# A change to a kernel

A Trainium2 kernel in Tile for eight cores. Each change is traced through the code before it is run; then its result is given, and at the end why.

## The inputs

From the reference program:

~~~python
kernel_name = 'mk_adaln_d1_jaxref_r4_ef538e'
~~~

The reference program's inputs, by name, type and shape, before any split over the cores:

~~~text
L0_attn_hidden_states: bfloat16 [4, 1024, 512]
L0_attn_Wq: bfloat16 [512, 512]
L0_attn_Wk: bfloat16 [512, 512]
L0_attn_Wv: bfloat16 [512, 512]
L0_attn_Wo: bfloat16 [512, 512]
L0_attn_bank_weights: bfloat16 [16, 4]
L0_attn_memories: bfloat16 [4, 16, 32, 32]
L0_attn_memory_norms: bfloat16 [4, 16, 32]
L0_ffn_w_gate: bfloat16 [512, 2048]
L0_ffn_w_up: bfloat16 [512, 2048]
L0_ffn_w_down: bfloat16 [2048, 512]
L0_c: bfloat16 [4, 512]
L0_wmod: bfloat16 [512, 3072]
~~~

## The kernel

This version passes the check below.

~~~python
from concourse import mybir, bass
from concourse.masks import make_identity
from concourse.libnrt import (
    TRN2_NUM_CORES_PER_NODE as NODE,
    PhysicalAddress,
    get_dma_mask_from_physical,
    logical_to_physical_core_id,
)
ET = mybir.EngineType
AF = mybir.ActivationFunctionType
OP = mybir.AluOpType
BF = mybir.dt.bfloat16
F32 = mybir.dt.float32
U16 = mybir.dt.uint16
AX = mybir.AxisListType.X
G = 256
TT = G // 128
NG = 512 // G
def input_shard_spec():
    return {
        "L0_attn_hidden_states": (("core_a", "core_b"), "hbm", None),
        "L0_c": (("core_a", "core_b"), None),
    }
def kernel(tc, ins, outs):
    nc = tc.nc
    V, S, T, P, D = nc.vector, nc.scalar, nc.tensor, nc.gpsimd, nc.sync
    x = ins["L0_attn_hidden_states"]
    out = outs[0][:, :, :].flatten().rearrange("(r p t f) -> r p t f", r=8, p=128, t=4)
    with (
        tc.sbuf_pool(name="const", bufs=1) as cp,
        tc.sbuf_pool(name="work", bufs=2) as wp,
        tc.psum_pool(name="ps", bufs=1) as pp,
    ):
        xs = cp.tile([128, 4, 512], BF, name="xs")
        xv = x[0].rearrange("(p t) f -> p t f", t=4)
        for g in range(NG):
            D.dma_start(out=xs[:, g * TT:(g + 1) * TT], in_=xv[:, g * TT:(g + 1) * TT])
        c4 = cp.tile([4, 128], BF, name="c4")
        D.dma_start(out=c4[:], in_=ins["L0_c"][0].rearrange("(k p) -> k p", p=128))
        mn = cp.tile([64, 32], BF, name="mn")
        P.dma_start(out=mn[:], in_=ins["L0_attn_memory_norms"][:, :, :].rearrange("n h d -> (n h) d"))
        bw = cp.tile([64, 4], BF, name="bw")
        for n in range(4):
            P.dma_start(out=bw[16 * n:16 * n + 16, :], in_=ins["L0_attn_bank_weights"][:, :])
        wq = cp.tile([128, 4, 512], BF, name="wq")
        D.dma_start(out=wq[:], in_=ins["L0_attn_Wq"][:, :].rearrange("(o p) i -> p o i", p=128))
        wmod = cp.tile([128, 4, 3072], BF, name="wmod")
        wmv = ins["L0_wmod"][:, :].rearrange("(k p) f -> p k f", p=128)
        D.dma_start(out=wmod[:, :, 0:1024], in_=wmv[:, :, 0:1024])
        mbd = cp.tile([128, 4, 4, 128], BF, name="mbd")
        P.memset(mbd[:], 0.0)
        memv = ins["L0_attn_memories"][:, :, :, :].rearrange("n (b h) d e -> h d b n e", h=4)
        for h in range(4):
            for b in range(4):
                D.dma_start(out=mbd[32 * h:32 * h + 32, b, :, 32 * h:32 * h + 32], in_=memv[h, :, b])
        wo = cp.tile([128, 4, 512], BF, name="wo")
        D.dma_start(out=wmod[:, :, 1024:1536], in_=wmv[:, :, 1024:1536])
        D.dma_start(out=wo[:], in_=ins["L0_attn_Wo"][:, :].rearrange("(o p) i -> p o i", p=128))
        D.dma_start(out=wmod[:, :, 1536:3072], in_=wmv[:, :, 1536:3072])
        wg = cp.tile([128, 4, 2048], BF, name="wg")
        wu = cp.tile([128, 4, 2048], BF, name="wu")
        wd = cp.tile([128, 4, 4, 512], BF, name="wd")
        for b in range(4):
            for w, nm in ((wg, "L0_ffn_w_gate"), (wu, "L0_ffn_w_up")):
                D.dma_start(out=w[:, :, 512 * b:512 * b + 512],
                            in_=ins[nm][:, :].rearrange("(k p) f -> p k f", p=128)[:, :, 512 * b:512 * b + 512])
        for b in range(4):
            D.dma_start(out=wd[:, b], in_=ins["L0_ffn_w_down"][512 * b:512 * b + 512, :].rearrange("(p j) f -> p j f", j=4))
        ident = cp.tile([128, 128], BF, name="ident")
        make_identity(nc, ident[:])
        sel = cp.tile([64, 16, 4, 32], BF, name="sel")
        V.tensor_copy(sel[:], ident[0:64, 0:64].rearrange("p (q h) -> p q h", h=4).unsqueeze(3).to_broadcast([64, 16, 4, 32]))
        ones = cp.tile([128, 128], BF, name="ones")
        V.memset(ones[:], 1.0)
        epsl = cp.tile([128, 1], F32, name="epsl")
        V.memset(epsl[:], 1e-5)
        cps = pp.tile([128, 4], BF, name="cps", tag="m", bufs=2)
        T.transpose(cps[:], c4[:], ident[0:4, 0:4])
        ce = cp.tile([128, 4], F32, name="ce")
        V.tensor_scalar(ce[:], cps[:], -80.0, None, OP.max)
        S.activation(ce[:], ce[:], AF.Exp, scale=-1.0)
        V.tensor_scalar(ce[:], ce[:], 1.0, None, OP.add)
        V.reciprocal(ce[:], ce[:])
        sc = cp.tile([128, 4], BF, name="sc")
        V.tensor_mul(sc[:], ce[:], cps[:])
        scb = cp.tile([128, 4, 128], BF, name="scb")
        for k in range(4):
            V.tensor_scalar(scb[:, k], ones[:], sc[:, k:k + 1], None, OP.mult)
        mod = cp.tile([128, 20], F32, name="mod")
        def modcols(lo, n):
            ps = pp.tile([128, n], F32, name="mps", tag="m", bufs=2)
            for m in range(n):
                for k in range(4):
                    T.matmul(ps[:, m:m + 1], wmod[:, k, (lo + m) * 128:(lo + m + 1) * 128], sc[:, k:k + 1], start=(k == 0), stop=(k == 3))
            V.tensor_copy(mod[:, lo:lo + n], ps[:])
        modcols(0, 8)
        V.tensor_scalar(mod[:, 4:8], mod[:, 4:8], 1.0, None, OP.add)
        wqT = cp.tile([128, 4, 512], BF, name="wqT")
        for i in range(4):
            ps = pp.tile([128, 4, 128], BF, name="tps", tag="m", bufs=2)
            for o in range(4):
                T.transpose(ps[:, o], wq[:, o, 128 * i:128 * i + 128], ident[:])
            V.tensor_copy(wqT[:, i], ps[:].rearrange("p a b -> p (a b)"))
        m16 = cp.tile([64, 4], F32, name="m16")
        V.tensor_reduce(m16[:], ident[0:64, 0:64].rearrange("p (n h) -> p n h", h=16), axis=AX, op=OP.add)
        m4 = cp.tile([64, 4], F32, name="m4")
        V.tensor_reduce(m4[:], ident[0:64, 0:64].rearrange("p (q h) -> p h q", h=4), axis=AX, op=OP.add)
        bmx = cp.tile([64, 1], F32, name="bmx")
        V.reduce_max(bmx[:], bw[:], axis=AX)
        bex = cp.tile([64, 4], F32, name="bex")
        V.tensor_scalar(bex[:], bw[:], bmx[:], None, OP.subtract)
        S.activation(bex[:], bex[:], AF.Exp)
        bsm = cp.tile([64, 1], F32, name="bsm")
        V.reduce_sum(bsm[:], bex[:], axis=AX)
        V.reciprocal(bsm[:], bsm[:])
        V.tensor_mul(bex[:], bex[:], m16[:])
        wact = cp.tile([64, 1], F32, name="wact")
        V.reduce_sum(wact[:], bex[:], axis=AX)
        V.tensor_mul(wact[:], wact[:], bsm[:])
        rs = cp.tile([64, 1], F32, name="rs")
        V.reduce_sum(rs[:], mn[:], axis=AX)
        g64 = cp.tile([64, 4, 16], F32, name="g64")
        V.tensor_copy(g64[:], m16[:].unsqueeze(2).to_broadcast([64, 4, 16]))
        aps = pp.tile([64, 1], F32, name="aps", tag="m", bufs=2)
        T.matmul(aps[:], g64[:].rearrange("p n h -> p (n h)"), rs[:], start=True, stop=True)
        act = cp.tile([64, 1], F32, name="act")
        V.tensor_scalar(act[:], aps[:], 1e-6, None, OP.is_ge)
        V.tensor_mul(wact[:], wact[:], act[:])
        mnr = cp.tile([64, 4, 32], BF, name="mnr")
        for h in range(4):
            V.tensor_scalar(mnr[:, h], mn[:], m4[:, h:h + 1], None, OP.mult)
        nps = pp.tile([128, 64], BF, name="nps", tag="m", bufs=2)
        T.transpose(nps[:], mnr[:].rearrange("p h d -> p (h d)"), ident[0:64, 0:64])
        nw = cp.tile([128, 4, 4, 4, 4], BF, name="nw")
        V.memset(nw[:], 0.0)
        for b in range(4):
            V.tensor_copy(nw[:, b, :, b, :], nps[:].rearrange("p (n b h) -> p n b h", n=4, b=4)[:, :, b, :])
        def norm_T(src, hT, add, mul):
            mv = wp.tile([128, TT, 2], F32, name="mv")
            for t in range(TT):
                st = wp.tile([128, 6], F32, name="st")
                V.bn_stats(st[:], src[t])
                V.bn_aggr(mv[:, t], st[:])
            rstd = wp.tile([128, TT], F32, name="rstd")
            S.activation(rstd[:], mv[:, :, 1], AF.Ln, bias=epsl[:])
            S.activation(rstd[:], rstd[:], AF.Exp, scale=-0.5)
            ps = pp.tile([128, 4, G], BF, name="hps", tag="m", bufs=2)
            for t in range(TT):
                xn = wp.tile([128, 512], BF, name="xn")
                V.tensor_scalar(xn[:], src[t], mv[:, t, 0:1], rstd[:, t:t + 1], OP.subtract, OP.mult)
                for k in range(4):
                    T.transpose(ps[:, k, 128 * t:128 * t + 128], xn[:, 128 * k:128 * k + 128], ident[:])
            for k in range(4):
                if k % 2:
                    S.activation(hT[:, k], ps[:, k], AF.Identity, bias=mod[:, add + k:add + k + 1], scale=mod[:, mul + k:mul + k + 1])
                else:
                    V.tensor_scalar(hT[:, k], ps[:, k], mod[:, mul + k:mul + k + 1], mod[:, add + k:add + k + 1], OP.mult, OP.add)
        x1 = cp.tile([128, 4, 512], BF, name="x1")
        woT = cp.tile([128, 4, 512], BF, name="woT")
        def prep_wo():
            modcols(8, 4)
            ga = mod[:, 8:12]
            s2 = cp.tile([128, 4], F32, name="s2")
            a2 = cp.tile([128, 4], F32, name="a2")
            V.tensor_scalar(s2[:], ga, 0.0, 0.5, OP.is_ge, OP.subtract)
            V.scalar_tensor_tensor(a2[:], ga, -1.0, ga, OP.mult, OP.max)
            V.scalar_tensor_tensor(ga, a2[:], 0.25, s2[:], OP.max, OP.mult)
            for o in range(4):
                V.tensor_scalar(wo[:, o], wo[:, o], mod[:, 8 + o:9 + o], 2.0, OP.mult, OP.mult)
            for i in range(4):
                ps = pp.tile([128, 4, 128], BF, name="tps", tag="m", bufs=2)
                for o in range(4):
                    T.transpose(ps[:, o], wo[:, o, 128 * i:128 * i + 128], ident[:])
                S.copy(woT[:, i], ps[:].rearrange("p a b -> p (a b)"))
        def attn_a(g):
            hT = wp.tile([128, 4, G], BF, name="hT")
            norm_T([xs[:, g * TT + t] for t in range(TT)], hT, 0, 4)
            sg = wp.tile([128, 4, G], BF, name="sg")
            for o2 in range(2):
                ps = pp.tile([128, 2, G], F32, name="qps", tag="a", bufs=4)
                for o in range(2):
                    for k in range(4):
                        T.matmul(ps[:, o], wqT[:, k, (2 * o2 + o) * 128:(2 * o2 + o + 1) * 128], hT[:, k], start=(k == 0), stop=(k == 3))
                r = wp.tile([128, 2, G], F32, name="r")
                S.activation(r[:], ps[:], AF.Relu, scale=-1.0)
                e = wp.tile([128, 2, G], BF, name="e")
                S.activation(e[:], r[:], AF.Exp, scale=-1.0)
                V.scalar_tensor_tensor(sg[:, 2 * o2:2 * o2 + 2], ps[:], 0.0, e[:], OP.max, OP.add)
            nm = pp.tile([64, G], F32, name="nm", tag="m", bufs=2)
            for b in range(4):
                T.matmul(nm[:], nw[:, b].rearrange("p n b h -> p (n b h)"), sg[:, b], start=(b == 0), stop=(b == 3))
            rc = wp.tile([64, G], F32, name="rc")
            V.tensor_scalar(rc[:], nm[:], 1e-6, None, OP.max)
            S.activation(rc[:], rc[:], AF.Ln)
            S.activation(rc[:], rc[:], AF.Exp, scale=-1.0)
            rb = wp.tile([64, G], BF, name="rb")
            V.tensor_scalar(rb[:], rc[:], wact[:], None, OP.mult)
            return sg, rb
        def attn_b(g, sg, rb):
            cmb = wp.tile([128, 4, G], BF, name="cmb")
            for b in range(4):
                cps_ = pp.tile([128, G], F32, name="cmps", tag="m", bufs=2)
                for n2 in range(2):
                    R = pp.tile([128, 2, G], F32, name="R", tag="a", bufs=4)
                    for n in range(2):
                        T.matmul(R[:, n], sel[:, (2 * n2 + n) * 4 + b].rearrange("p h d -> p (h d)"), rb[:], start=True, stop=True)
                    s = wp.tile([128, 2, G], BF, name="s")
                    V.tensor_tensor(s[:], R[:], sg[:, b].unsqueeze(1).to_broadcast([128, 2, G]), OP.mult)
                    for n in range(2):
                        T.matmul(cps_[:], mbd[:, b, 2 * n2 + n], s[:, n], start=(n2 == 0 and n == 0), stop=(n2 == 1 and n == 1))
                S.copy(cmb[:, b], cps_[:])
            for t in range(TT):
                ps = pp.tile([128, 512], F32, name="ops", tag="a", bufs=4)
                for b in range(4):
                    T.matmul(ps[:], cmb[:, b, 128 * t:128 * t + 128], woT[:, b], start=(b == 0), stop=(b == 3))
                V.tensor_tensor(x1[:, g * TT + t], ps[:], xs[:, g * TT + t], OP.add)
            h2 = wp.tile([128, 4, G], BF, name="h2")
            norm_T([x1[:, g * TT + t] for t in range(TT)], h2, 12, 16)
            return h2
        gbb = cp.tile([128, 512], F32, name="gbb")
        def prep_gb():
            gps = pp.tile([128, 512], F32, name="gps", tag="m", bufs=2)
            for k in range(4):
                T.matmul(gps[:], scb[:, k], wmod[:, k, 2560:3072], start=(k == 0), stop=(k == 3))
            s2 = wp.tile([128, 512], F32, name="sgb", tag="r")
            a2 = wp.tile([128, 512], F32, name="agb", tag="r")
            V.tensor_copy(gbb[:], gps[:])
            V.tensor_scalar(s2[:], gbb[:], 0.0, 0.5, OP.is_ge, OP.subtract)
            V.scalar_tensor_tensor(a2[:], gbb[:], -1.0, gbb[:], OP.mult, OP.max)
            V.scalar_tensor_tensor(gbb[:], a2[:], 0.25, s2[:], OP.max, OP.mult)
        def gate_up(b, h2):
            h = wp.tile([128, 4, G], BF, name="h", bufs=3)
            for j2 in range(2):
                gp = pp.tile([128, 2, G], F32, name="gp", tag="a", bufs=4)
                up = pp.tile([128, 2, G], F32, name="up", tag="a", bufs=4)
                for ps, w in ((gp, wg), (up, wu)):
                    for j in range(2):
                        for k in range(4):
                            wv = w[:, k, 512 * b:512 * b + 512].rearrange("p (m j) -> p j m", j=4)
                            T.matmul(ps[:, j], wv[:, 2 * j2 + j], h2[:, k], start=(k == 0), stop=(k == 3))
                sl = wp.tile([128, 2, G], BF, name="sl")
                S.activation(sl[:], gp[:], AF.Silu)
                uc = wp.tile([128, 2, G], BF, name="uc")
                S.copy(uc[:], up[:])
                V.tensor_tensor(h[:, 2 * j2:2 * j2 + 2], sl[:], uc[:], OP.mult)
            a = wp.tile([128, 4, G], BF, name="a")
            V.tensor_scalar(a[:].bitcast(U16), h[:].bitcast(U16), 0x7FFF, None, OP.bitwise_and)
            ev, od = a[:].rearrange("p (m j) g -> p j m g", j=2)[:, 0], a[:].rearrange("p (m j) g -> p j m g", j=2)[:, 1]
            c = wp.tile([128, 2, G], BF, name="c")
            n = wp.tile([128, 2, G], BF, name="n")
            V.tensor_tensor(c[:], ev, od, OP.is_ge)
            V.tensor_tensor(n[:], ev, od, OP.is_lt)
            f = wp.tile([128, 2, G], BF, name="f")
            V.tensor_tensor(f[:], a[:, 0:2], a[:, 2:4], OP.is_ge)
            q = wp.tile([128, 2, G], BF, name="q")
            V.tensor_tensor(q[:, 0], a[:, 0], a[:, 3], OP.is_ge)
            V.tensor_tensor(q[:, 1], a[:, 1], a[:, 2], OP.is_ge)
            k4 = wp.tile([128, 4, G], BF, name="k4")
            V.tensor_tensor(k4[:, 0:2], f[:], q[:], OP.add)
            V.tensor_tensor(k4[:, 2], f[:, 0], q[:, 1], OP.add)
            V.tensor_tensor(k4[:, 3], f[:, 1], q[:, 0], OP.add)
            V.tensor_tensor(k4[:, 0], k4[:, 0], c[:, 0], OP.add)
            V.tensor_tensor(k4[:, 1], k4[:, 1], n[:, 0], OP.add)
            V.tensor_tensor(k4[:, 2], k4[:, 2], n[:, 1], OP.add)
            V.tensor_tensor(k4[:, 3], k4[:, 3], c[:, 1], OP.add)
            hs = wp.tile([128, 4, G], BF, name="hs", bufs=3)
            V.scalar_tensor_tensor(hs[:, 0:2], k4[:, 0:2], 2.0, h[:, 0:2], OP.is_ge, OP.mult)
            V.scalar_tensor_tensor(hs[:, 2:4], k4[:, 2:4], 1.0, h[:, 2:4], OP.is_le, OP.mult)
            return hs
        outs_sb = cp.tile([128, 4, 512], BF, name="outs_sb")
        def down(b, hs, acc):
            for t in range(TT):
                for j in range(4):
                    T.matmul(acc[t][:], hs[:, j, 128 * t:128 * t + 128], wd[:, b, j], start=(b == 0 and j == 0), stop=(b == 3 and j == 3))
        def finish(g, acc):
            for t in range(TT):
                y = wp.tile([128, 512], BF, name="y")
                V.scalar_tensor_tensor(y[:], acc[t][:], 2.0, gbb[:], OP.mult, OP.mult)
                V.tensor_tensor(outs_sb[:, g * TT + t], y[:], x1[:, g * TT + t], OP.add)
        ab = [attn_a(g) for g in range(NG)]
        prep_wo()
        modcols(12, 8)
        V.tensor_scalar(mod[:, 16:20], mod[:, 16:20], 1.0, None, OP.add)
        prep_gb()
        h2s = [attn_b(g, *ab[g]) for g in range(NG)]
        for g in range(NG):
            acc = [pp.tile([128, 512], F32, name=f"acc{t}", tag="acc", bufs=2) for t in range(TT)]
            prev = None
            for b in range(4):
                hs = gate_up(b, h2s[g])
                if prev is not None:
                    down(b - 1, prev, acc)
                prev = hs
            down(3, prev, acc)
            finish(g, acc)
        every = cp.tile([128, 7, 4, 512], BF, name="every")
        with tc.collective(replica_groups=[list(range(8))], shared_outs=[every[:]], sems=4) as cc:
            for arm in tc.SwitchCoreId([ET.Pool, ET.SP], n=4 * NODE):
                rank = arm.logical % 8
                dst = logical_to_physical_core_id(arm.logical - rank, arm.node_id_4, trn_type="TRN2")
                if rank == 0:
                    cc.wait_entry_barrier(synchronizes=[every[:]])
                    for t in range(4):
                        D.dma_start(out=out[0, :, t], in_=outs_sb[:, t])
                        cc.wait_inc(cc.sems[t], 7 * 8, acquire=[every[:, :, t]])
                        D.dma_start(out=out[1:8, :, t].rearrange("r p f -> p r f"), in_=every[:, :, t])
                else:
                    mask = get_dma_mask_from_physical(arm.pa.phys, dst)
                    mask = sum(1 << e for e in [e for e in range(16) if mask >> e & 1][:8])
                    pa = PhysicalAddress.from_phys(dst)
                    for t in range(4):
                        cc.remote_dma(every[:, rank - 1, t], outs_sb[:, t], remote_sem=cc.sems[t],
                                      pid=pa.pnc, routing_id=pa.rid, dma_engine_mask=mask)
~~~

## The check

Each version is built for the chip and then run in the instruction-level simulator with its race detector on. The run must end, and the outputs must be finite and agree with the reference within bounds. A version can fail by a data race, a semaphore race, a deadlock, NaN or inf, wrong values, a read of memory that it has not written, or a refusal by the build. The simulator fills memory that was never written with NaN and refuses most reads of bytes that still belong to an earlier tile. Tile gives a tile its slot at its first write; tiles of one tag take their slots in the order in which the code first writes them, while other ready work may be reordered; a deadlock over slots is found when the kernel is built.

## Change 1, to the kernel above

~~~diff
--- before.py
+++ after.py
@@ -13,13 +13,11 @@
 F32 = mybir.dt.float32
 U16 = mybir.dt.uint16
 AX = mybir.AxisListType.X
-G = 256
-TT = G // 128
-NG = 512 // G
+ALL = ("core_a", "core_b", "hbm")
 def input_shard_spec():
     return {
         "L0_attn_hidden_states": (("core_a", "core_b"), "hbm", None),
-        "L0_c": (("core_a", "core_b"), None),
+        "L0_wmod": (None, ALL),
     }
 def kernel(tc, ins, outs):
     nc = tc.nc
@@ -31,268 +29,289 @@
         tc.sbuf_pool(name="work", bufs=2) as wp,
         tc.psum_pool(name="ps", bufs=1) as pp,
     ):
+        c16 = cp.tile([16, 128], BF, name="c16")
+        D.dma_start(out=c16[:], in_=ins["L0_c"][:, :].rearrange("b (k p) -> (b k) p", p=128))
+        wmod = cp.tile([128, 4, 384], BF, name="wmod")
+        D.dma_start(out=wmod[:], in_=ins["L0_wmod"][:, :].rearrange("(k p) f -> p k f", p=128))
         xs = cp.tile([128, 4, 512], BF, name="xs")
         xv = x[0].rearrange("(p t) f -> p t f", t=4)
-        for g in range(NG):
-            D.dma_start(out=xs[:, g * TT:(g + 1) * TT], in_=xv[:, g * TT:(g + 1) * TT])
-        c4 = cp.tile([4, 128], BF, name="c4")
-        D.dma_start(out=c4[:], in_=ins["L0_c"][0].rearrange("(k p) -> k p", p=128))
+        D.dma_start(out=xs[:, 0], in_=xv[:, 0])
+        bw = cp.tile([16, 4], BF, name="bw")
+        S.dma_start(out=bw[:], in_=ins["L0_attn_bank_weights"][:, :])
         mn = cp.tile([64, 32], BF, name="mn")
-        P.dma_start(out=mn[:], in_=ins["L0_attn_memory_norms"][:, :, :].rearrange("n h d -> (n h) d"))
-        bw = cp.tile([64, 4], BF, name="bw")
-        for n in range(4):
-            P.dma_start(out=bw[16 * n:16 * n + 16, :], in_=ins["L0_attn_bank_weights"][:, :])
+        S.dma_start(out=mn[:], in_=ins["L0_attn_memory_norms"][:, :, :].rearrange("n h d -> (n h) d"))
         wq = cp.tile([128, 4, 512], BF, name="wq")
         D.dma_start(out=wq[:], in_=ins["L0_attn_Wq"][:, :].rearrange("(o p) i -> p o i", p=128))
-        wmod = cp.tile([128, 4, 3072], BF, name="wmod")
-        wmv = ins["L0_wmod"][:, :].rearrange("(k p) f -> p k f", p=128)
-        D.dma_start(out=wmod[:, :, 0:1024], in_=wmv[:, :, 0:1024])
-        mbd = cp.tile([128, 4, 4, 128], BF, name="mbd")
-        P.memset(mbd[:], 0.0)
-        memv = ins["L0_attn_memories"][:, :, :, :].rearrange("n (b h) d e -> h d b n e", h=4)
-        for h in range(4):
-            for b in range(4):
-                D.dma_start(out=mbd[32 * h:32 * h + 32, b, :, 32 * h:32 * h + 32], in_=memv[h, :, b])
+        D.dma_start(out=xs[:, 1:4], in_=xv[:, 1:4])
+        mem = cp.tile([128, 4, 4, 32], BF, name="mem")
+        D.dma_start(out=mem[:], in_=ins["L0_attn_memories"][:, :, :, :].rearrange("n (b h) d e -> (h d) n b e", b=4))
         wo = cp.tile([128, 4, 512], BF, name="wo")
-        D.dma_start(out=wmod[:, :, 1024:1536], in_=wmv[:, :, 1024:1536])
         D.dma_start(out=wo[:], in_=ins["L0_attn_Wo"][:, :].rearrange("(o p) i -> p o i", p=128))
-        D.dma_start(out=wmod[:, :, 1536:3072], in_=wmv[:, :, 1536:3072])
         wg = cp.tile([128, 4, 2048], BF, name="wg")
         wu = cp.tile([128, 4, 2048], BF, name="wu")
         wd = cp.tile([128, 4, 4, 512], BF, name="wd")
-        for b in range(4):
+        def load_gu(b):
             for w, nm in ((wg, "L0_ffn_w_gate"), (wu, "L0_ffn_w_up")):
                 D.dma_start(out=w[:, :, 512 * b:512 * b + 512],
                             in_=ins[nm][:, :].rearrange("(k p) f -> p k f", p=128)[:, :, 512 * b:512 * b + 512])
-        for b in range(4):
+        def load_d(b):
             D.dma_start(out=wd[:, b], in_=ins["L0_ffn_w_down"][512 * b:512 * b + 512, :].rearrange("(p j) f -> p j f", j=4))
+        load_gu(0)
+        load_gu(1)
+        load_d(0)
+        load_d(1)
+        load_gu(2)
+        load_gu(3)
+        load_d(2)
+        load_d(3)
         ident = cp.tile([128, 128], BF, name="ident")
         make_identity(nc, ident[:])
+        ones = cp.tile([128, 128], F32, name="ones")
+        V.memset(ones[:], 1.0)
+        mhalf = cp.tile([128, 1], F32, name="mhalf")
+        V.memset(mhalf[:], -0.5)
+        tt = cp.tile([128, 1], F32, name="tt")
+        S.activation(tt[:], ones[:, 0:1], AF.Exp)
+        cps = pp.tile([128, 16], BF, name="cps", tag="m", bufs=3)
+        T.transpose(cps[:], c16[:], ident[0:16, 0:16])
+        th = cp.tile([128, 16], F32, name="th")
+        S.activation(th[:], cps[:], AF.Tanh, scale=0.5)
+        sc = cp.tile([128, 4, 4], BF, name="sc")
+        V.scalar_tensor_tensor(sc[:].rearrange("p b k -> p (b k)"), th[:], 1.0, cps[:], OP.add, OP.mult)
+        mps = pp.tile([128, 3, 4], F32, name="mps", tag="m", bufs=3)
+        for i in range(3):
+            for k in range(4):
+                T.matmul(mps[:, i], wmod[:, k, 128 * i:128 * i + 128], sc[:, :, k], start=(k == 0), stop=(k == 3))
+        msrc = cp.tile([128, 8, 3], F32, name="msrc")
+        V.tensor_scalar(msrc[:].rearrange("p (b z) i -> p b z i", z=2),
+                        mps[:].rearrange("p i b -> p b i").unsqueeze(2).to_broadcast([128, 4, 2, 3]), 0.5, None, OP.mult)
+        mdst = cp.tile([128, 8, 3], F32, name="mdst")
+        with tc.collective(replica_groups=[list(range(8))], shared_outs=[mdst[:]], sems=1) as cc:
+            inc = cc.remote_dma_broadcast_einops(mdst[:], msrc[:], remote_sem=cc.sems[0], rearrange="R p S f -> S p R f")
+            cc.wait_inc(cc.sems[0], inc, acquire=[mdst[:]])
+        mod = cp.tile([128, 24], F32, name="mod")
+        V.tensor_copy(mod[:], mdst[:].rearrange("p r i -> p (r i)"))
+        m6 = mod[:].rearrange("p (a z k) -> p a z k", z=3, k=4)
+        V.tensor_scalar(m6[:, :, 1], mdst[:].rearrange("p r i -> p (r i)").rearrange("p (a z k) -> p a z k", z=3, k=4)[:, :, 1], 1.0, None, OP.add)
+        mnr = cp.tile([64, 4, 32], BF, name="mnr")
+        m4 = cp.tile([16, 4], BF, name="m4")
+        m16 = cp.tile([64, 4], F32, name="m16")
         sel = cp.tile([64, 16, 4, 32], BF, name="sel")
+        sel2 = cp.tile([16, 4, 32], BF, name="sel2")
+        m4f = cp.tile([64, 4], F32, name="m4f")
+        V.tensor_reduce(m16[:], ident[0:64, 0:64].rearrange("p (n h) -> p n h", h=16), axis=AX, op=OP.add)
+        V.tensor_reduce(m4f[:], ident[0:64, 0:64].rearrange("p (q h) -> p h q", h=4), axis=AX, op=OP.add)
+        V.tensor_copy(m4[:], m4f[0:16, :])
+        V.tensor_copy(sel2[:], m4[:].unsqueeze(2).to_broadcast([16, 4, 32]))
         V.tensor_copy(sel[:], ident[0:64, 0:64].rearrange("p (q h) -> p q h", h=4).unsqueeze(3).to_broadcast([64, 16, 4, 32]))
-        ones = cp.tile([128, 128], BF, name="ones")
-        V.memset(ones[:], 1.0)
-        epsl = cp.tile([128, 1], F32, name="epsl")
-        V.memset(epsl[:], 1e-5)
-        cps = pp.tile([128, 4], BF, name="cps", tag="m", bufs=2)
-        T.transpose(cps[:], c4[:], ident[0:4, 0:4])
-        ce = cp.tile([128, 4], F32, name="ce")
-        V.tensor_scalar(ce[:], cps[:], -80.0, None, OP.max)
-        S.activation(ce[:], ce[:], AF.Exp, scale=-1.0)
-        V.tensor_scalar(ce[:], ce[:], 1.0, None, OP.add)
-        V.reciprocal(ce[:], ce[:])
-        sc = cp.tile([128, 4], BF, name="sc")
-        V.tensor_mul(sc[:], ce[:], cps[:])
-        scb = cp.tile([128, 4, 128], BF, name="scb")
-        for k in range(4):
-            V.tensor_scalar(scb[:, k], ones[:], sc[:, k:k + 1], None, OP.mult)
-        mod = cp.tile([128, 20], F32, name="mod")
-        def modcols(lo, n):
-            ps = pp.tile([128, n], F32, name="mps", tag="m", bufs=2)
-            for m in range(n):
-                for k in range(4):
-                    T.matmul(ps[:, m:m + 1], wmod[:, k, (lo + m) * 128:(lo + m + 1) * 128], sc[:, k:k + 1], start=(k == 0), stop=(k == 3))
-            V.tensor_copy(mod[:, lo:lo + n], ps[:])
-        modcols(0, 8)
-        V.tensor_scalar(mod[:, 4:8], mod[:, 4:8], 1.0, None, OP.add)
+        def norm_T(src, a, act_k):
+            st = wp.tile([128, 6], F32, name="st")
+            V.bn_stats(st[:], src)
+            mv = wp.tile([128, 2], F32, name="mv")
+            V.bn_aggr(mv[:], st[:])
+            rstd = wp.tile([128, 1], F32, name="rstd")
+            V.tensor_scalar(rstd[:], mv[:, 1:2], 1e-5, None, OP.add)
+            P.tensor_tensor(rstd[:], rstd[:], mhalf[:], OP.pow)
+            xn = wp.tile([128, 512], BF, name="xn")
+            V.tensor_scalar(xn[:], src, mv[:, 0:1], rstd[:], OP.subtract, OP.mult)
+            ps = pp.tile([128, 4, 128], BF, name="hps", tag="m", bufs=3)
+            for k in range(4):
+                T.transpose(ps[:, k], xn[:, 128 * k:128 * k + 128], ident[:])
+            hT = wp.tile([128, 4, 128], BF, name="hT", bufs=3)
+            for k in range(4):
+                sh, scl = mod[:, 12 * a + k:12 * a + k + 1], mod[:, 12 * a + 4 + k:12 * a + 5 + k]
+                if k in act_k:
+                    S.activation(hT[:, k], ps[:, k], AF.Identity, bias=sh, scale=scl)
+                else:
+                    V.tensor_scalar(hT[:, k], ps[:, k], scl, sh, OP.mult, OP.add)
+            return hT
         wqT = cp.tile([128, 4, 512], BF, name="wqT")
-        for i in range(4):
-            ps = pp.tile([128, 4, 128], BF, name="tps", tag="m", bufs=2)
+        def prep_wq():
+            for i in range(4):
+                ps = pp.tile([128, 4, 128], BF, name="tps", tag="a", bufs=4)
+                for o in range(4):
+                    T.transpose(ps[:, o], wq[:, o, 128 * i:128 * i + 128], ident[:])
+                (S.copy if i % 2 else V.tensor_copy)(wqT[:, i], ps[:].rearrange("p a b -> p (a b)"))
+        nw = cp.tile([128, 4, 4, 4, 4], BF, name="nw")
+        mbd = cp.tile([128, 4, 4, 4, 32], BF, name="mbd")
+        def prep_norms():
+            P.memset(nw[:], 0.0)
+            for h in range(4):
+                V.tensor_scalar(mnr[:, h], mn[:], m4f[:, h:h + 1], None, OP.mult)
+            nps = pp.tile([128, 64], BF, name="nps", tag="m", bufs=3)
+            T.transpose(nps[:], mnr[:].rearrange("p h d -> p (h d)"), ident[0:64, 0:64])
+            for b in range(4):
+                V.tensor_copy(nw[:, b, :, b, :], nps[:].rearrange("p (n b h) -> p n b h", n=4, b=4)[:, :, b, :])
+        def prep_mem():
+            bmx = cp.tile([16, 1], F32, name="bmx")
+            V.reduce_max(bmx[:], bw[:], axis=AX)
+            bex = cp.tile([16, 4], F32, name="bex")
+            V.tensor_scalar(bex[:], bw[:], bmx[:], None, OP.subtract)
+            S.activation(bex[:], bex[:], AF.Exp)
+            bsm = cp.tile([16, 1], F32, name="bsm")
+            V.reduce_sum(bsm[:], bex[:], axis=AX)
+            V.reciprocal(bsm[:], bsm[:])
+            rs = cp.tile([64, 1], F32, name="rs")
+            V.reduce_sum(rs[:], mn[:], axis=AX)
+            rsn = cp.tile([64, 4], F32, name="rsn")
+            V.tensor_scalar(rsn[:], m16[:], rs[:], None, OP.mult)
+            aps = pp.tile([16, 4], F32, name="aps", tag="m", bufs=3)
+            T.matmul(aps[:], ones[0:64, 0:16], rsn[:], start=True, stop=True)
+            act = cp.tile([16, 4], F32, name="act")
+            V.tensor_scalar(act[:], aps[:], 1e-6, None, OP.is_ge)
+            V.scalar_tensor_tensor(act[:], act[:], bsm[:], bex[:], OP.mult, OP.mult)
+            dg = cp.tile([16, 4, 16], BF, name="dg")
+            V.tensor_tensor(dg[:], ident[0:16, 0:16].unsqueeze(1).to_broadcast([16, 4, 16]), act[:].unsqueeze(2).to_broadcast([16, 4, 16]), OP.mult)
+            wps = pp.tile([128, 64], F32, name="wps", tag="m", bufs=3)
+            T.matmul(wps[:], sel2[:].rearrange("p h d -> p (h d)"), dg[:].rearrange("p n h -> p (n h)"), start=True, stop=True)
+            wm = cp.tile([128, 4, 4, 4], BF, name="wm")
+            V.tensor_copy(wm[:].rearrange("p n b h -> p (n b h)"), wps[:])
+            for n in range(4):
+                V.tensor_tensor(mbd[:, n], mem[:, n].unsqueeze(2).to_broadcast([128, 4, 4, 32]),
+                                wm[:, n].unsqueeze(3).to_broadcast([128, 4, 4, 32]), OP.mult)
+        woT = cp.tile([128, 4, 512], BF, name="woT")
+        gbb = cp.tile([128, 512], F32, name="gbb")
+        def clip_gate(lo):
+            g = mod[:, lo:lo + 4]
+            s2 = cp.tile([128, 4], F32, name=f"s2{lo}")
+            a2 = cp.tile([128, 4], F32, name=f"a2{lo}")
+            V.tensor_scalar(s2[:], g, 0.0, 0.5, OP.is_ge, OP.subtract)
+            V.scalar_tensor_tensor(a2[:], g, -1.0, g, OP.mult, OP.max)
+            V.tensor_scalar(a2[:], a2[:], 0.25, 2.0, OP.max, OP.mult)
+            V.tensor_mul(g, a2[:], s2[:])
+        def prep_wo():
+            clip_gate(8)
             for o in range(4):
-                T.transpose(ps[:, o], wq[:, o, 128 * i:128 * i + 128], ident[:])
-            V.tensor_copy(wqT[:, i], ps[:].rearrange("p a b -> p (a b)"))
-        m16 = cp.tile([64, 4], F32, name="m16")
-        V.tensor_reduce(m16[:], ident[0:64, 0:64].rearrange("p (n h) -> p n h", h=16), axis=AX, op=OP.add)
-        m4 = cp.tile([64, 4], F32, name="m4")
-        V.tensor_reduce(m4[:], ident[0:64, 0:64].rearrange("p (q h) -> p h q", h=4), axis=AX, op=OP.add)
-        bmx = cp.tile([64, 1], F32, name="bmx")
-        V.reduce_max(bmx[:], bw[:], axis=AX)
-        bex = cp.tile([64, 4], F32, name="bex")
-        V.tensor_scalar(bex[:], bw[:], bmx[:], None, OP.subtract)
-        S.activation(bex[:], bex[:], AF.Exp)
-        bsm = cp.tile([64, 1], F32, name="bsm")
-        V.reduce_sum(bsm[:], bex[:], axis=AX)
-        V.reciprocal(bsm[:], bsm[:])
-        V.tensor_mul(bex[:], bex[:], m16[:])
-        wact = cp.tile([64, 1], F32, name="wact")
-        V.reduce_sum(wact[:], bex[:], axis=AX)
-        V.tensor_mul(wact[:], wact[:], bsm[:])
-        rs = cp.tile([64, 1], F32, name="rs")
-        V.reduce_sum(rs[:], mn[:], axis=AX)
-        g64 = cp.tile([64, 4, 16], F32, name="g64")
-        V.tensor_copy(g64[:], m16[:].unsqueeze(2).to_broadcast([64, 4, 16]))
-        aps = pp.tile([64, 1], F32, name="aps", tag="m", bufs=2)
-        T.matmul(aps[:], g64[:].rearrange("p n h -> p (n h)"), rs[:], start=True, stop=True)
-        act = cp.tile([64, 1], F32, name="act")
-        V.tensor_scalar(act[:], aps[:], 1e-6, None, OP.is_ge)
-        V.tensor_mul(wact[:], wact[:], act[:])
-        mnr = cp.tile([64, 4, 32], BF, name="mnr")
-        for h in range(4):
-            V.tensor_scalar(mnr[:, h], mn[:], m4[:, h:h + 1], None, OP.mult)
-        nps = pp.tile([128, 64], BF, name="nps", tag="m", bufs=2)
-        T.transpose(nps[:], mnr[:].rearrange("p h d -> p (h d)"), ident[0:64, 0:64])
-        nw = cp.tile([128, 4, 4, 4, 4], BF, name="nw")
-        V.memset(nw[:], 0.0)
-        for b in range(4):
-            V.tensor_copy(nw[:, b, :, b, :], nps[:].rearrange("p (n b h) -> p n b h", n=4, b=4)[:, :, b, :])
-        def norm_T(src, hT, add, mul):
-            mv = wp.tile([128, TT, 2], F32, name="mv")
-            for t in range(TT):
-                st = wp.tile([128, 6], F32, name="st")
-                V.bn_stats(st[:], src[t])
-                V.bn_aggr(mv[:, t], st[:])
-            rstd = wp.tile([128, TT], F32, name="rstd")
-            S.activation(rstd[:], mv[:, :, 1], AF.Ln, bias=epsl[:])
-            S.activation(rstd[:], rstd[:], AF.Exp, scale=-0.5)
-            ps = pp.tile([128, 4, G], BF, name="hps", tag="m", bufs=2)
-            for t in range(TT):
-                xn = wp.tile([128, 512], BF, name="xn")
-                V.tensor_scalar(xn[:], src[t], mv[:, t, 0:1], rstd[:, t:t + 1], OP.subtract, OP.mult)
-                for k in range(4):
-                    T.transpose(ps[:, k, 128 * t:128 * t + 128], xn[:, 128 * k:128 * k + 128], ident[:])
-            for k in range(4):
-                if k % 2:
-                    S.activation(hT[:, k], ps[:, k], AF.Identity, bias=mod[:, add + k:add + k + 1], scale=mod[:, mul + k:mul + k + 1])
-                else:
-                    V.tensor_scalar(hT[:, k], ps[:, k], mod[:, mul + k:mul + k + 1], mod[:, add + k:add + k + 1], OP.mult, OP.add)
-        x1 = cp.tile([128, 4, 512], BF, name="x1")
-        woT = cp.tile([128, 4, 512], BF, name="woT")
-        def prep_wo():
-            modcols(8, 4)
-            ga = mod[:, 8:12]
-            s2 = cp.tile([128, 4], F32, name="s2")
-            a2 = cp.tile([128, 4], F32, name="a2")
-            V.tensor_scalar(s2[:], ga, 0.0, 0.5, OP.is_ge, OP.subtract)
-            V.scalar_tensor_tensor(a2[:], ga, -1.0, ga, OP.mult, OP.max)
-            V.scalar_tensor_tensor(ga, a2[:], 0.25, s2[:], OP.max, OP.mult)
-            for o in range(4):
-                V.tensor_scalar(wo[:, o], wo[:, o], mod[:, 8 + o:9 + o], 2.0, OP.mult, OP.mult)
+                V.tensor_scalar(wo[:, o], wo[:, o], mod[:, 8 + o:9 + o], None, OP.mult)
             for i in range(4):
-                ps = pp.tile([128, 4, 128], BF, name="tps", tag="m", bufs=2)
+                ps = pp.tile([128, 4, 128], BF, name="tps", tag="a", bufs=4)
                 for o in range(4):
                     T.transpose(ps[:, o], wo[:, o, 128 * i:128 * i + 128], ident[:])
-                S.copy(woT[:, i], ps[:].rearrange("p a b -> p (a b)"))
+                (S.copy if i % 2 else V.tensor_copy)(woT[:, i], ps[:].rearrange("p a b -> p (a b)"))
+        def prep_gb():
+            clip_gate(20)
+            gps = pp.tile([128, 512], F32, name="gps", tag="a", bufs=4)
+            for k in range(4):
+                dgb = wp.tile([128, 128], F32, name="dgb")
+                P.tensor_scalar(dgb[:], ident[:], mod[:, 20 + k:21 + k], None, OP.mult)
+                T.matmul(gps[:, 128 * k:128 * k + 128], ones[:], dgb[:], start=True, stop=True)
+            S.copy(gbb[:], gps[:])
+        x1 = cp.tile([128, 4, 512], BF, name="x1")
+        sgs = cp.tile([128, 4, 4, 128], BF, name="sgs")
         def attn_a(g):
-            hT = wp.tile([128, 4, G], BF, name="hT")
-            norm_T([xs[:, g * TT + t] for t in range(TT)], hT, 0, 4)
-            sg = wp.tile([128, 4, G], BF, name="sg")
-            for o2 in range(2):
-                ps = pp.tile([128, 2, G], F32, name="qps", tag="a", bufs=4)
-                for o in range(2):
-                    for k in range(4):
-                        T.matmul(ps[:, o], wqT[:, k, (2 * o2 + o) * 128:(2 * o2 + o + 1) * 128], hT[:, k], start=(k == 0), stop=(k == 3))
-                r = wp.tile([128, 2, G], F32, name="r")
-                S.activation(r[:], ps[:], AF.Relu, scale=-1.0)
-                e = wp.tile([128, 2, G], BF, name="e")
-                S.activation(e[:], r[:], AF.Exp, scale=-1.0)
-                V.scalar_tensor_tensor(sg[:, 2 * o2:2 * o2 + 2], ps[:], 0.0, e[:], OP.max, OP.add)
-            nm = pp.tile([64, G], F32, name="nm", tag="m", bufs=2)
+            hT = norm_T(xs[:, g], 0, (1, 3))
+            ps = pp.tile([128, 4, 128], F32, name="qps", tag="a", bufs=4)
+            for o in range(4):
+                for k in range(4):
+                    T.matmul(ps[:, o], wqT[:, k, 128 * o:128 * o + 128], hT[:, k], start=(k == 0), stop=(k == 3))
+            r = wp.tile([128, 4, 128], F32, name="r")
+            S.activation(r[:], ps[:], AF.Relu, scale=-1.0)
+            e = wp.tile([128, 4, 128], BF, name="e")
+            S.activation(e[:], r[:], AF.Exp, scale=-1.0)
+            V.scalar_tensor_tensor(sgs[:, g], ps[:], 0.0, e[:], OP.max, OP.add)
+        def attn_b(g):
+            sg = sgs[:, g]
+            nm = pp.tile([64, 128], F32, name="nm", tag="m", bufs=3)
             for b in range(4):
                 T.matmul(nm[:], nw[:, b].rearrange("p n b h -> p (n b h)"), sg[:, b], start=(b == 0), stop=(b == 3))
-            rc = wp.tile([64, G], F32, name="rc")
+            rc = wp.tile([64, 128], F32, name="rc")
             V.tensor_scalar(rc[:], nm[:], 1e-6, None, OP.max)
-            S.activation(rc[:], rc[:], AF.Ln)
-            S.activation(rc[:], rc[:], AF.Exp, scale=-1.0)
-            rb = wp.tile([64, G], BF, name="rb")
-            V.tensor_scalar(rb[:], rc[:], wact[:], None, OP.mult)
-            return sg, rb
-        def attn_b(g, sg, rb):
-            cmb = wp.tile([128, 4, G], BF, name="cmb")
+            rb = wp.tile([64, 128], BF, name="rb")
+            with nc.allow_low_precision("bf16 operand of the next matmul"):
+                V.reciprocal(rb[:], rc[:])
+            cps_ = pp.tile([128, 4, 128], F32, name="cmps", tag="m", bufs=3)
             for b in range(4):
-                cps_ = pp.tile([128, G], F32, name="cmps", tag="m", bufs=2)
-                for n2 in range(2):
-                    R = pp.tile([128, 2, G], F32, name="R", tag="a", bufs=4)
-                    for n in range(2):
-                        T.matmul(R[:, n], sel[:, (2 * n2 + n) * 4 + b].rearrange("p h d -> p (h d)"), rb[:], start=True, stop=True)
-                    s = wp.tile([128, 2, G], BF, name="s")
-                    V.tensor_tensor(s[:], R[:], sg[:, b].unsqueeze(1).to_broadcast([128, 2, G]), OP.mult)
-                    for n in range(2):
-                        T.matmul(cps_[:], mbd[:, b, 2 * n2 + n], s[:, n], start=(n2 == 0 and n == 0), stop=(n2 == 1 and n == 1))
-                S.copy(cmb[:, b], cps_[:])
-            for t in range(TT):
-                ps = pp.tile([128, 512], F32, name="ops", tag="a", bufs=4)
-                for b in range(4):
-                    T.matmul(ps[:], cmb[:, b, 128 * t:128 * t + 128], woT[:, b], start=(b == 0), stop=(b == 3))
-                V.tensor_tensor(x1[:, g * TT + t], ps[:], xs[:, g * TT + t], OP.add)
-            h2 = wp.tile([128, 4, G], BF, name="h2")
-            norm_T([x1[:, g * TT + t] for t in range(TT)], h2, 12, 16)
-            return h2
-        gbb = cp.tile([128, 512], F32, name="gbb")
-        def prep_gb():
-            gps = pp.tile([128, 512], F32, name="gps", tag="m", bufs=2)
-            for k in range(4):
-                T.matmul(gps[:], scb[:, k], wmod[:, k, 2560:3072], start=(k == 0), stop=(k == 3))
-            s2 = wp.tile([128, 512], F32, name="sgb", tag="r")
-            a2 = wp.tile([128, 512], F32, name="agb", tag="r")
-            V.tensor_copy(gbb[:], gps[:])
-            V.tensor_scalar(s2[:], gbb[:], 0.0, 0.5, OP.is_ge, OP.subtract)
-            V.scalar_tensor_tensor(a2[:], gbb[:], -1.0, gbb[:], OP.mult, OP.max)
-            V.scalar_tensor_tensor(gbb[:], a2[:], 0.25, s2[:], OP.max, OP.mult)
-        def gate_up(b, h2):
-            h = wp.tile([128, 4, G], BF, name="h", bufs=3)
-            for j2 in range(2):
-                gp = pp.tile([128, 2, G], F32, name="gp", tag="a", bufs=4)
-                up = pp.tile([128, 2, G], F32, name="up", tag="a", bufs=4)
-                for ps, w in ((gp, wg), (up, wu)):
-                    for j in range(2):
+                R = pp.tile([128, 4, 128], F32, name="R", tag="a", bufs=4)
+                for n in range(4):
+                    T.matmul(R[:, n], sel[:, n * 4 + b].rearrange("p h d -> p (h d)"), rb[:], start=True, stop=True)
+                s = wp.tile([128, 4, 128], BF, name="s")
+                sgb = sg[:, b].unsqueeze(1).to_broadcast([128, 4, 128])
+                if b % 2:
+                    Rb = wp.tile([128, 4, 128], BF, name="Rb")
+                    S.copy(Rb[:], R[:])
+                    V.tensor_tensor(s[:], Rb[:], sgb, OP.mult)
+                else:
+                    V.tensor_tensor(s[:], R[:], sgb, OP.mult)
+                for n in range(4):
+                    T.matmul(cps_[:, b], mbd[:, n, b].rearrange("p h e -> p (h e)"), s[:, n], start=(n == 0), stop=(n == 3))
+            cmb = wp.tile([128, 4, 128], BF, name="cmb")
+            S.copy(cmb[:], cps_[:])
+            ps = pp.tile([128, 512], F32, name="ops", tag="m", bufs=3)
+            for b in range(4):
+                T.matmul(ps[:], cmb[:, b], woT[:, b], start=(b == 0), stop=(b == 3))
+            V.tensor_tensor(x1[:, g], ps[:], xs[:, g], OP.add)
+            return norm_T(x1[:, g], 1, (0, 1, 2, 3) if g else (1, 3))
+        def gate_up(u, h2):
+            sl = wp.tile([128, 4, 2, 128], BF, name="sl")
+            uc = wp.tile([128, 4, 2, 128], BF, name="uc")
+            for z in range(2):
+                b = 2 * u + z
+                for w, dst, fn in ((wg, sl, AF.Silu), (wu, uc, AF.Copy)):
+                    ps = pp.tile([128, 4, 128], F32, name="gu", tag="a", bufs=4)
+                    wv = w[:, :, 512 * b:512 * b + 512].rearrange("p k (m j) -> p k j m", j=4)
+                    for j in range(4):
                         for k in range(4):
-                            wv = w[:, k, 512 * b:512 * b + 512].rearrange("p (m j) -> p j m", j=4)
-                            T.matmul(ps[:, j], wv[:, 2 * j2 + j], h2[:, k], start=(k == 0), stop=(k == 3))
-                sl = wp.tile([128, 2, G], BF, name="sl")
-                S.activation(sl[:], gp[:], AF.Silu)
-                uc = wp.tile([128, 2, G], BF, name="uc")
-                S.copy(uc[:], up[:])
-                V.tensor_tensor(h[:, 2 * j2:2 * j2 + 2], sl[:], uc[:], OP.mult)
-            a = wp.tile([128, 4, G], BF, name="a")
+                            T.matmul(ps[:, j], wv[:, k, j], h2[:, k], start=(k == 0), stop=(k == 3))
+                    S.activation(dst[:, :, z], ps[:], fn)
+            h = wp.tile([128, 4, 256], BF, name="h")
+            V.tensor_tensor(h[:], sl[:].rearrange("p j z g -> p j (z g)"), uc[:].rearrange("p j z g -> p j (z g)"), OP.mult)
+            a = wp.tile([128, 4, 256], BF, name="a")
             V.tensor_scalar(a[:].bitcast(U16), h[:].bitcast(U16), 0x7FFF, None, OP.bitwise_and)
-            ev, od = a[:].rearrange("p (m j) g -> p j m g", j=2)[:, 0], a[:].rearrange("p (m j) g -> p j m g", j=2)[:, 1]
-            c = wp.tile([128, 2, G], BF, name="c")
-            n = wp.tile([128, 2, G], BF, name="n")
-            V.tensor_tensor(c[:], ev, od, OP.is_ge)
+            ev, od = a[:, 0:4:2], a[:, 1:4:2]
+            M = wp.tile([128, 4, 256], BF, name="M")
+            V.tensor_tensor(M[:, 0:4:3], ev, od, OP.max)
+            V.tensor_tensor(M[:, 1:3], ev, od, OP.min)
+            n = wp.tile([128, 2, 256], BF, name="n")
             V.tensor_tensor(n[:], ev, od, OP.is_lt)
-            f = wp.tile([128, 2, G], BF, name="f")
-            V.tensor_tensor(f[:], a[:, 0:2], a[:, 2:4], OP.is_ge)
-            q = wp.tile([128, 2, G], BF, name="q")
-            V.tensor_tensor(q[:, 0], a[:, 0], a[:, 3], OP.is_ge)
-            V.tensor_tensor(q[:, 1], a[:, 1], a[:, 2], OP.is_ge)
-            k4 = wp.tile([128, 4, G], BF, name="k4")
-            V.tensor_tensor(k4[:, 0:2], f[:], q[:], OP.add)
-            V.tensor_tensor(k4[:, 2], f[:, 0], q[:, 1], OP.add)
-            V.tensor_tensor(k4[:, 3], f[:, 1], q[:, 0], OP.add)
-            V.tensor_tensor(k4[:, 0], k4[:, 0], c[:, 0], OP.add)
-            V.tensor_tensor(k4[:, 1], k4[:, 1], n[:, 0], OP.add)
-            V.tensor_tensor(k4[:, 2], k4[:, 2], n[:, 1], OP.add)
-            V.tensor_tensor(k4[:, 3], k4[:, 3], c[:, 1], OP.add)
-            hs = wp.tile([128, 4, G], BF, name="hs", bufs=3)
-            V.scalar_tensor_tensor(hs[:, 0:2], k4[:, 0:2], 2.0, h[:, 0:2], OP.is_ge, OP.mult)
-            V.scalar_tensor_tensor(hs[:, 2:4], k4[:, 2:4], 1.0, h[:, 2:4], OP.is_le, OP.mult)
+            w = wp.tile([128, 2, 256], BF, name="w")
+            V.tensor_tensor(w[:], M[:, 0:2], M[:, 2:4], OP.is_ge)
+            st = wp.tile([128, 2, 256], BF, name="sct")
+            V.tensor_tensor(st[:, 0], w[:, 0], w[:, 1], OP.add)
+            V.tensor_scalar(st[:, 1], st[:, 0], -1.0, 2.0, OP.mult, OP.add)
+            kp = wp.tile([128, 4, 256], BF, name="kp")
+            V.tensor_tensor(kp[:, 0:4:2], st[:], n[:], OP.is_gt)
+            V.tensor_tensor(kp[:, 1:4:2], st[:], kp[:, 0:4:2], OP.subtract)
+            hs = wp.tile([128, 4, 2, 128], BF, name="hs", bufs=3)
+            V.tensor_tensor(hs[:].rearrange("p j z g -> p j (z g)"), h[:], kp[:], OP.mult)
             return hs
         outs_sb = cp.tile([128, 4, 512], BF, name="outs_sb")
-        def down(b, hs, acc):
-            for t in range(TT):
+        def down(u, hs, acc):
+            for z in range(2):
                 for j in range(4):
-                    T.matmul(acc[t][:], hs[:, j, 128 * t:128 * t + 128], wd[:, b, j], start=(b == 0 and j == 0), stop=(b == 3 and j == 3))
+                    T.matmul(acc[:], hs[:, j, z], wd[:, 2 * u + z, j], start=(u == 0 and z == 0 and j == 0), stop=(u == 1 and z == 1 and j == 3))
         def finish(g, acc):
-            for t in range(TT):
-                y = wp.tile([128, 512], BF, name="y")
-                V.scalar_tensor_tensor(y[:], acc[t][:], 2.0, gbb[:], OP.mult, OP.mult)
-                V.tensor_tensor(outs_sb[:, g * TT + t], y[:], x1[:, g * TT + t], OP.add)
-        ab = [attn_a(g) for g in range(NG)]
+            y = wp.tile([128, 512], BF, name="y")
+            V.tensor_tensor(y[:], acc[:], gbb[:], OP.mult)
+            V.tensor_tensor(outs_sb[:, g], y[:], x1[:, g], OP.add)
+        prep_wq()
+        attn_a(0)
+        prep_norms()
+        prep_mem()
         prep_wo()
-        modcols(12, 8)
-        V.tensor_scalar(mod[:, 16:20], mod[:, 16:20], 1.0, None, OP.add)
+        h2 = {}
+        h2[0] = attn_b(0)
+        for g in range(1, 4):
+            attn_a(g)
+        tt2 = cp.tile([128, 1], F32, name="tt2")
+        S.activation(tt2[:], sgs[:, 3, 0, 0:1], AF.Silu)
         prep_gb()
-        h2s = [attn_b(g, *ab[g]) for g in range(NG)]
-        for g in range(NG):
-            acc = [pp.tile([128, 512], F32, name=f"acc{t}", tag="acc", bufs=2) for t in range(TT)]
-            prev = None
-            for b in range(4):
-                hs = gate_up(b, h2s[g])
-                if prev is not None:
-                    down(b - 1, prev, acc)
-                prev = hs
-            down(3, prev, acc)
-            finish(g, acc)
+        pend = []
+        def flush(n):
+            while len(pend) > n:
+                g, u, hs, acc = pend.pop(0)
+                down(u, hs, acc)
+                if u == 1:
+                    finish(g, acc)
+        h2[1] = attn_b(1)
+        for g in range(4):
+            if g + 2 < 4:
+                h2[g + 2] = attn_b(g + 2)
+            acc = pp.tile([128, 512], F32, name="acc", tag="acc", bufs=1)
+            for u in range(2):
+                hs = gate_up(u, h2[g])
+                pend.append((g, u, hs, acc))
+                flush(1)
+        flush(0)
         every = cp.tile([128, 7, 4, 512], BF, name="every")
         with tc.collective(replica_groups=[list(range(8))], shared_outs=[every[:]], sems=4) as cc:
             for arm in tc.SwitchCoreId([ET.Pool, ET.SP], n=4 * NODE):
~~~

### Trace

**Step 1. Hunks in order.**
- Header: `G`, `TT`, `NG` go and `ALL` arrives. `L0_wmod` is sharded eight ways on its columns, and `L0_c` becomes whole.
- Loads: `c16` [16,128], `wmod` [128,4,384], `bw` [16,4] and `mem` [128,4,4,32] are new or reshaped. Weight loads are reordered.
- Setup: `ones` becomes F32. `mhalf`, `tt`, `th`, `sc` [128,4,4], `mps`, `msrc` and `mdst` arrive with a first collective that uses one semaphore; `mod` becomes [128,24].
- `norm_T`: one 128-token group, Pool `pow`, `hT` with bufs=3.
- Prep functions: bank weights move from `rb` into `mbd`, and gates go through `clip_gate`.
- `attn_a`/`attn_b`: 128 tokens, `sgs` constant. Tag "m" has 3 banks, "a" 4, "acc" 1.
- `gate_up`, `down`, `finish`: two chunks per trip, a new mask, and a `pend` queue.

**Step 2. Conditioning vector.** `c16` row b*4+k holds c[b,128k:128k+128]. The transpose gives `cps` column b*4+k. `th` is tanh(c/2), and `(th + 1) * cps` is 2·silu(c). The factor 2 leaves at `0.5, None, OP.mult` into `msrc`. One PSUM operand enters that vector instruction, the other being SBUF, so the single-PSUM-input rule in the Trainium skill's "PSUM — Partial Sum Buffer" holds. `mps[:, i]` is [128,4] from `sc[:, :, k]`. The three groups in the bank run one after another; `start` for i=1 clears bits but leaves i=0's finished data.

**Step 3. Does the exchange put columns where `mod` reads them?** Rank r owns wmod columns 384r..384r+383, which are chunks 3r, 3r+1 and 3r+2. `msrc[p, 2b+z, i]` is batch b's value for destination 2b+z. The rearrange "R p S f -> S p R f" sends slot S to rank S and files it at R, so `mdst[p, r, i]` flattened is chunk 3r+i. Rank 0 gives chunks 0–2, rank 3 gives 9–11, rank 7 gives 21–23. The unchanged tail stores rank r at `out[r]`, with out flattened as batch then half, so rank 2b+z holds batch b. The ALL order (core_a, core_b, hbm) agrees with this. `m6[:, :, 1]` is chunks 4–7 and 16–19, the two scales.

**Step 4. Is the first collective ordered?** `mdst` is declared shared, no local instruction writes it, and `acquire=[mdst[:]]` follows the wait for `inc` as returned by the helper. Both `mdst` readers follow it. `msrc` is never rewritten, so a late send cannot read changed bytes. The body of the helper and its entry handling are not printed. Nothing printed breaks the exchange.

**Step 5. `norm_T`.** The variance plus 1e-5 goes to SBUF, then `P.tensor_tensor(rstd[:], rstd[:], mhalf[:], OP.pow)` with both operands in SBUF, legal memory for Pool. `mhalf` is memset to -0.5 on all 128 partitions before use. Whether Pool takes `pow` the Trainium skill does not say. The base is at least 1e-5, so no NaN comes from the values. Shift and scale are at 12a+k and 12a+4+k: 0–7, then 12–19.

**Step 6. Could `hT` with 3 slots deadlock?** First writes: T1 attn_a(0), T2 h2[0], T3–T5 attn_a(1..3), T6 h2[1], T7 h2[2], T8 h2[3]. T2 lives until the gate matmuls of g=0. T3, T4 and T5 end at their own `qps` matmuls. With slots from a free pool, T5 takes the slot of T3 or T4; strict rotation would point T5 at T2's slot, before T2's last read, but the scheduler allocates from free slots. T6 and T7 then make three live tiles with T2. T8 follows `gate_up(1, h2[0])` in the code, so it has T2's slot. The count just suffices.

**Step 7. PSUM tags.** 3 + 4 + 1 = 8 banks, each tile at most 2 KiB. In `attn_b`, `cmps` is held while four `R` tiles pass through "a"; `nm` is read before, `ops` and `hps` come after. For "acc": g=0,u=1 flushes down(0,0). g=1,u=0 flushes down(0,1) and `finish(0)`. Only g=1,u=1 first writes acc for g=1. The last trip, `flush(0)`, runs down(3,1) and finish(3). One slot serves.

**Step 8. Memory weights.** `mem` row h*32+d; its DRAM n step 16384 equals 4×4096, so n and b fold into one dim. `sel2` has a one where p%4==h, so `wps[(h d), n, j]` is act[j,n] when j%4==h and else zero. Then `mbd[:, n, b]` holds mem in the matching block and zeros elsewhere, fully written over all 4×4×32 columns. `aps[j,n]` sums `rsn` over all 64 partitions, giving bank n's total in each row. Head softmax `bex*bsm` is per row of `bw`, with one multiplication by `act`. `rb` loses the weight, so it is applied once.

**Step 9. Gates.** `clip_gate` gives 2·max(|g|,0.25)·(±0.5), the former product with its 2. `prep_wo` and `finish` drop their factor 2. `gps` column 128k+j sums `dgb` down partitions, leaving gate element 128k+j. Pool reads `ident` and `mod`, both SBUF. Four `start=True` groups take disjoint columns and none accumulates later.

**Step 10. Mask.** `M` is max01, min01, min23, max23: 0:4:3 fills 0 and 3, 1:3 fills 1 and 2. w0 = max01≥min23 and w1 = min01≥max23, so their sum counts survivors of the first pair. Case a=(5,3,4,1): w=(1,0), st=(1,1), n=(0,0), kp=(1,0,1,0), correct. Tie of all four: w=(1,1), st=(2,0), kp=(1,1,0,0), as before. Case (1,2,3,4): st=(0,2), n=(1,1), kp=(0,0,1,1). All four planes of `M` and `kp` are written before being read.

**Step 11. FFN layout.** `dst[:, :, z]` fills both halves of `sl` and `uc`. `hs[:, j, z]` is 128 features by 128 tokens and meets `wd[:, 2u+z, j]`, row 512b+4m+j, matching `wv[:, k, j]`. Start is at u=z=j=0, stop at u=1,z=1,j=3. `tt2` reads `sgs[:, 3]` after attn_a(3) wrote it.

**Step 12. Weighing.** No definite fault appears. The remaining doubts are the unprinted broadcast helper, Pool `pow`, and the tight `hT` count. The riskiest new access is the read of `mdst`, closed by `cc.wait_inc(cc.sems[0], inc, acquire=[mdst[:]])`. The forecast is a pass.

Verdict before the run: it passes the check (chance of passing: 83 in 100).

### Result

The version passed the check.

## Why change 1 passed

A near version read memory that it had not written, or went out of bounds:

~~~text
concourse.bass_interp.WorkerFailure: Worker process crashed during simulation: 1 (exit code 1), 2 (exit code 1), 3 (exit code 1), 4 (exit code 1), 5 (exit code 1), 6 (exit code 1), 8 (exit code 1)
Worker 1 raised ValueError: bw_109: access pattern [[64, 4], [1, 64]] at element offset 0, with 2-byte elements, spans bytes [0, 128) of each partition, counted from the tensor's first byte there, but the tensor's bytes there are [0, 8). On trn2 a run past the end does not wrap into the next partition: it lands on whatever is allocated after the tensor in the same one. Keep the access inside the tensor, or allocate one tensor that covers the whole range
[cut]
~~~

From that version to this one (the hunks that bear on the fault; one other is left out):

~~~diff
--- before.py
+++ after.py
@@ -37,6 +37,6 @@
         xv = x[0].rearrange("(p t) f -> p t f", t=4)
         D.dma_start(out=xs[:, 0], in_=xv[:, 0])
-        bw = cp.tile([64, 4], BF, name="bw")
-        S.dma_start(out=bw[:].rearrange("(n h) k -> n h k", n=4), in_=ins["L0_attn_bank_weights"][:, :].unsqueeze(0).to_broadcast([4, 16, 4]))
+        bw = cp.tile([16, 4], BF, name="bw")
+        S.dma_start(out=bw[:], in_=ins["L0_attn_bank_weights"][:, :])
         mn = cp.tile([64, 32], BF, name="mn")
         S.dma_start(out=mn[:], in_=ins["L0_attn_memory_norms"][:, :, :].rearrange("n h d -> (n h) d"))
@@ -144,29 +144,25 @@
                 V.tensor_copy(nw[:, b, :, b, :], nps[:].rearrange("p (n b h) -> p n b h", n=4, b=4)[:, :, b, :])
         def prep_mem():
-            bmx = cp.tile([64, 1], F32, name="bmx")
+            bmx = cp.tile([16, 1], F32, name="bmx")
             V.reduce_max(bmx[:], bw[:], axis=AX)
-            bex = cp.tile([64, 4], F32, name="bex")
+            bex = cp.tile([16, 4], F32, name="bex")
             V.tensor_scalar(bex[:], bw[:], bmx[:], None, OP.subtract)
             S.activation(bex[:], bex[:], AF.Exp)
-            bsm = cp.tile([64, 1], F32, name="bsm")
+            bsm = cp.tile([16, 1], F32, name="bsm")
             V.reduce_sum(bsm[:], bex[:], axis=AX)
             V.reciprocal(bsm[:], bsm[:])
-            V.tensor_mul(bex[:], bex[:], m16[:])
-            wact = cp.tile([64, 1], F32, name="wact")
-            V.reduce_sum(wact[:], bex[:], axis=AX)
-            V.tensor_mul(wact[:], wact[:], bsm[:])
             rs = cp.tile([64, 1], F32, name="rs")
             V.reduce_sum(rs[:], mn[:], axis=AX)
-            g64 = cp.tile([64, 4, 16], F32, name="g64")
-            V.tensor_copy(g64[:], m16[:].unsqueeze(2).to_broadcast([64, 4, 16]))
-            aps = pp.tile([64, 1], F32, name="aps", tag="m", bufs=3)
-            T.matmul(aps[:], g64[:].rearrange("p n h -> p (n h)"), rs[:], start=True, stop=True)
-            act = cp.tile([64, 1], F32, name="act")
+            rsn = cp.tile([64, 4], F32, name="rsn")
+            V.tensor_scalar(rsn[:], m16[:], rs[:], None, OP.mult)
+            aps = pp.tile([16, 4], F32, name="aps", tag="m", bufs=3)
+            T.matmul(aps[:], ones[0:64, 0:16], rsn[:], start=True, stop=True)
+            act = cp.tile([16, 4], F32, name="act")
             V.tensor_scalar(act[:], aps[:], 1e-6, None, OP.is_ge)
-            V.tensor_mul(wact[:], wact[:], act[:])
-            dg = cp.tile([64, 64], BF, name="dg")
-            V.tensor_scalar(dg[:], ident[0:64, 0:64], wact[:], None, OP.mult)
+            V.scalar_tensor_tensor(act[:], act[:], bsm[:], bex[:], OP.mult, OP.mult)
+            dg = cp.tile([16, 4, 16], BF, name="dg")
+            V.tensor_tensor(dg[:], ident[0:16, 0:16].unsqueeze(1).to_broadcast([16, 4, 16]), act[:].unsqueeze(2).to_broadcast([16, 4, 16]), OP.mult)
             wps = pp.tile([128, 64], F32, name="wps", tag="m", bufs=3)
-            T.matmul(wps[:], sel2[:].rearrange("p h d -> p (h d)"), dg[:], start=True, stop=True)
+            T.matmul(wps[:], sel2[:].rearrange("p h d -> p (h d)"), dg[:].rearrange("p n h -> p (n h)"), start=True, stop=True)
             wm = cp.tile([128, 4, 4, 4], BF, name="wm")
             V.tensor_copy(wm[:].rearrange("p n b h -> p (n b h)"), wps[:])
~~~

The bank-weight load is where the near version broke. The near version filled a 64-row `bw` in one DMA whose destination was `bw[:].rearrange("(n h) k -> n h k", n=4)`. Dim 0 there is n, with a step of 16 rows of 4 elements: the message's `[64, 4]`. The h and k dims merge into `[1, 64]`, 64 elements along one partition. That spans bytes [0, 128) where the tile owns [0, 8).

The rule, stated by the Trainium skill's DMA page, is that an SBUF access takes its partition from dim 0 alone; later dims run on inside the row. The message states the second half: a run past the end does not wrap into the next partition.

This version loads `bw` as [16, 4] with `S.dma_start(out=bw[:], in_=ins["L0_attn_bank_weights"][:, :])`, one row per partition. The replication of `bw` over n is no longer needed, because n stays on its four columns: `rsn` puts each row's norm sum in its bank's column, the matmul with `ones[0:64, 0:16]` returns each bank's total in all 16 rows of `aps` [16, 4], and `dg` [16, 4, 16] holds `ident` times `act` per n. So no SBUF operand on this path needs partitions in a later dim. The original kernel was protected by four DMAs into `bw[16 * n:16 * n + 16, :]`.

The near run shows only the refused access; no chip run is shown.

The trace in hindsight. Step 8 carried the bank-weight path: `sel2`, `wps`, `aps` and `mbd` recount correctly, so weight and activity enter once. It never tested the DMA into `bw` [16, 4] for its partition dim, the place where the near version fell. Steps 4 and 5 left the broadcast helper and Pool `pow` open; the pass settles both for the simulator only. Step 6 assumed free-slot allocation for `hT`; the build passing shows no deadlock there.

To carry over. When a change reshapes an SBUF tile on the SBUF side of a DMA, write out its [step, count] list and check that partitions are stepped by dim 0 only and that the later dims stay inside the tile's row.
